# A change to a kernel

A Trainium2 kernel in raw Bass. Each change is traced through the code before it is run; then its result is given, and at the end why.

## The inputs

From the reference program:

~~~python
kernel_name = 'mk_sandwich_d1_jaxref_r8_f3b1ac'
~~~

The reference program's inputs, by name, type and shape:

~~~text
L0_attn_hidden_states: float32 [2, 512, 512]
L0_attn_in_proj_w: float32 [10304, 512]
L0_attn_conv_weight: float32 [6144, 4]
L0_attn_conv_bias: float32 [6144]
L0_attn_dt_bias: float32 [64]
L0_attn_A_log: float32 [64]
L0_attn_D: float32 [64]
L0_attn_norm_weight: float32 [4096]
L0_attn_out_proj_w: float32 [512, 4096]
L0_ffn_gate_q: int32 [1792, 512]
L0_ffn_gate_s: float32 [1792, 4]
L0_ffn_up_q: int32 [1792, 512]
L0_ffn_up_s: float32 [1792, 4]
L0_ffn_down_q: int32 [512, 1792]
L0_ffn_down_s: float32 [512, 14]
~~~

## The kernel

This version passes the check below. Parts that the changes do not touch are left out, as marked.

~~~python
from contextlib import ExitStack
import concourse.bass as bass
from concourse import mybir
F32 = mybir.dt.float32
F32R = mybir.dt.float32r
I32 = mybir.dt.int32
ALU = mybir.AluOpType
ACT = mybir.ActivationFunctionType
P = 128
DM = 512
NB, L = 2, 512
T = NB * L
NH, HD, NS = 64, 64, 128
NG = 8
HG = NH // NG
Q = 128
NC = L // Q
NT = T // Q
KT = DM // P
GW = HG * HD
CT = GW // P
NTILE = 2 + 2 * CT
NCONV = 2 + CT
TAPS = 4
NPAR = NCONV * (TAPS + 1) + 2 * CT
PD, PNW = NCONV * (TAPS + 1), NCONV * (TAPS + 1) + CT
FI = 1792
FT = FI // P
EPS = 1e-5
NU = NB * NG
DT, WE, CUM, DEC = range(4)
TILES = [(True, 0), (True, 1), (True, 2), (False, 0), (True, 3), (True, 4), (True, 5), (False, 1), (False, 2), (False, 3)]
BANKS = [0, 1, 2, 0, 1, 2, 0, 1, 2, 1]
ACC_SLOTS = [k % 2 if conv else None for conv, k in TILES]
ALL_CONV = 7
SLOTS = [([0], [1]), ([2, 3], [4]), ([5], [6, 7]), ([8], [9])]
SPLIT_AT = [1, 1, 2, 2, 3, 3, 4, 4, 5, 5]
AFTER = 2 * NC - 1
def tiles_in_part(p, rounds):
    return [r - p for r in rounds if 0 <= r - p < NT]
def tiles_up_to(n, conv):
    return sum(k == conv for k, _ in TILES[:n])
def last_user(n, same):
    back = [m for m in range(n) if same[m] == same[n]]
    return (back[-1], 0) if back else (max(m for m in range(NTILE) if same[m] == same[n]), 1)
def mixer_and_ffn(nc, x, win, wdt, wo, parg, hpar, consts, gu_q, gu_s, dn_q, dn_s, out):
    cum_dram = nc.dram_tensor("cum_dram", [NH, T], F32, kind="Internal").ap()
    ecum_dram = nc.dram_tensor("ecum_dram", [NH, T], F32, kind="Internal").ap()
    cum_rows = cum_dram.rearrange("(g h) (t i) -> g t h i", g=NG, t=NT)
    ecum_rows = ecum_dram.rearrange("(g k s) (t i) -> g t s k i", g=NG, k=CT, t=NT)
    with ExitStack() as ctx:
        def sem(name):
            return ctx.enter_context(nc.semaphore(name))
        def sb(name, shape, dt, scope=ctx):
            return scope.enter_context(nc.sbuf_tensor(name, shape, dt))
        xT_hi = sb("xT_hi", [P, KT, T], F32R)
        xT_lo = sb("xT_lo", [P, KT, T], F32R)
        oacc = sb("oacc", [P, NT, DM], F32)
# ... lines 59 to 65 left out
        ident, tri, mask4, ones = (con[:, i, :] for i in range(4))
# ... lines 67 to 70 left out
        wo_hi = sb("wo_hi", [P, CT, DM], F32R, mix)
        wo_lo = sb("wo_lo", [P, CT, DM], F32R, mix)
# ... lines 73 to 84 left out
        ysq = sb("ysq", [P, CT * Q], F32, mix)
        zbuf = sb("zbuf", [P, CT, Q], F32, mix)
        z_hi = sb("z_hi", [P, CT, Q], F32R, mix)
        z_lo = sb("z_lo", [P, CT, Q], F32R, mix)
# ... lines 89 to 95 left out
        rms = sb("rms", [P, 2], F32, mix)
# ... lines 97 to 107 left out
        bank = [ctx.enter_context(nc.psum_tensor(f"bank{i}", [P, DM], F32)) for i in range(8)]
        B_OP, B_XT, B_S, B_YD, B_YO = bank[3:8]
# ... lines 110 to 119 left out
        normed, xtp, xt_hi_done, xt_lo_done = (sem(n) for n in ("normed", "xtp", "xt_hi_done", "xt_lo_done"))
        wdt_split, dt_mm, pre_pe, pre_act, pre_dve = (
            sem(n) for n in ("wdt_split", "dt_mm", "pre_pe", "pre_act", "pre_dve"))
        ip_done, tap0, taps, th_done, xc_done = (sem(n) for n in ("ip_done", "tap0", "taps", "th_done", "xc_done"))
# ... lines 124 to 127 left out
        st_done, xt_done, yd_done, yo_done, dh_done, ssq_done, op_done = (
            sem(n) for n in ("st_done", "xt_done", "yd_done", "yo_done", "dh_done", "ssq_done", "op_done"))
        diff_done, e_done, sq_done, z_hi_done = sem("diff_done"), sem("e_done"), sem("sq_done"), sem("z_hi_done")
        sm_done, bt_done, xdt_done, m_done, yl_done, t1_done, y_done, h_done, z_lo_done = (
            sem(n) for n in ("sm_done", "bt_done", "xdt_done", "m_done", "yl_done", "t1_done", "y_done",
                             "h_done", "z_lo_done"))
        ms_done, oacc_done = sem("ms_done"), sem("oacc_done")
        dx_done, xw_done, hd_done, z_done, ysum_half, ysum, r_done = (
            sem(n) for n in ("dx_done", "xw_done", "hd_done", "z_done", "ysum_half", "ysum", "r_done"))
# ... lines 137 to 145 left out
        def wait(eng, s, n):
            if not isinstance(n, int) or n > 0:
                eng.wait_ge(s, n)
        def groups(eng, body):
            body(0)
            with eng.Fori(1, NG - 1) as g:
                body(g)
            body(NG - 1)
        def pairs(eng, body):
            body(0)
            with eng.Fori(1, FT // 2 - 1) as j:
                body(j)
            body(FT // 2 - 1)
        def following(b, c, u, more):
            return (b, c + 1, u) if c < NC - 1 else (1 - b, 0, u + 1) if more else None
        def half(i):
            return slice(i % 2 * DM, (i % 2 + 1) * DM)
        def x2_bank(t):
            return B_XT if t < NC else bank[6 + t % 2]
        def last_group(g):
            return isinstance(g, int) and g == NG - 1
        def steps(g):
            for b in range(NB):
                for c in range(NC):
                    more = not (b == NB - 1 and last_group(g))
                    yield b, c, g * NB + b, (g * NB + b) * NC + c, more, (g + b), 1 - b
        def wait_tile_read(eng, n, u):
            if TILES[n][0]:
                wait(eng, taps, u * NCONV + tiles_up_to(n + 1, True))
            else:
                wait(eng, xc_done, u * NTILE + n + 1)
        def cumb_loads(u, c):
            return u * (NC // 2) + c // 2 + 1
        def ecum_loads(u, c):
            return u + 1 if c == 2 else u * 2 + (c + 1) // 2
        def wait_y(eng, u, q, c):
            if c == 0:
                eng.wait_ge(yl_done, q + 1)
            else:
                eng.wait_ge(y_done, u * (NC - 1) + c)
# ... lines 186 to 197 left out
        def _(sp):
# ... lines 199 to 205 left out
            def load_w(g, n):
                wait(sp, w_hi_done, g * NTILE + n - 1)
                wait(sp, w_lo_done, g * NTILE + n - 1)
                sp.dma_start(w_raw[:, n % 2, :], win[g, :, n, :]).then_inc(s_raw[n % 2], 16)
            def load_wo(g):
                wait(sp, wo_lo_done, g)
                sp.dma_start(wo_raw[:], wo[g]).then_inc(s_woraw, 16)
            def load_cum(g, b, c, u, q):
                t = b * NC + c
                wait(sp, yd_done, q - 1)
                sp.dma_start(cumb[:, c % 2, :, :], cum_rows[g, t].unsqueeze(0).broadcast_to([P, HG, Q])
                             ).then_inc(s_cumb[c % 2], 16)
            def load_ecum(g, b, c, u):
                t = b * NC + c
                if c > 0:
                    wait(sp, y_done, u * (NC - 1) + (0, 0, -1, 1)[c])
                    for par_ in range(2):
                        sp.dma_start(ecum[par_ * HD:(par_ + 1) * HD, c % 2, :, :],
                                     ecum_rows[g, t, par_].unsqueeze(0).broadcast_to([HD, CT, Q])
                                     ).then_inc(s_ecum[c % 2], 16)
# ... lines 226 to 240 left out
            def body(g):
                for b, c, u, q, more, gn, bn in steps(g):
# ... lines 243 to 255 left out
                    elif st == 1:
                        sp.wait_ge(wo_lo_done, NG)
                        for t in range(4):
                            load_x(t)
                    elif st == NC:
                        sp.wait_ge(ip_done, NU * NTILE)
                        load_f(0)
            def load_x(t):
                wait(sp, x2tp, t - 3)
                sp.dma_start(xin[:, t % 4, :], x[t * P:(t + 1) * P, :]).then_inc(s_xin[t % 4], 16)
            def load_f(i):
                wait(sp, f_lo_done, i)
                sp.dma_start(f_q[:], gu_q[i]).then_inc(s_fq, 16)
                sp.dma_start(f_s[:], gu_s[i].unsqueeze(0).broadcast_to([P, 2 * DM])).then_inc(s_fs, 16)
            def load_down(i):
                wait(sp, f_lo_done, FT + max(i - 1, 0))
                w = half(i)
                sp.dma_start(f_q[:, w], dn_q[i]).then_inc(s_down[i % 2], 16)
                sp.dma_start(f_s[:, w], dn_s[i].unsqueeze(0).broadcast_to([P, DM])).then_inc(s_down[i % 2], 16)
            groups(sp, body)
            for t in range(4, NT):
                load_x(t)
            with sp.Fori(1, FT) as i:
                load_f(i)
            for i in range(FT):
                load_down(i)
            for t in range(NT):
                sp.wait_ge(y_out[t % 2], t // 2 + 1)
                sp.dma_start(out[t * P:(t + 1) * P, :], oacc[:, t, :]).then_inc(s_out, 16)
            sp.wait_ge(s_out, 16 * NT)
        @block.tensor
        def _(pe):
            def split_product(o, l_hi, l_lo, r_hi, r_lo, first, final):
                nc.tensor.matmul(o, l_hi, r_hi, start=first, stop=False)
                nc.tensor.matmul(o, l_hi, r_lo, start=False, stop=False)
                return nc.tensor.matmul(o, l_lo, r_hi, start=False, stop=final)
            def project(g, b, n, u):
                k0 = u * NTILE + n
                wait(pe, w_hi_done, g * NTILE + n + 1)
                wait(pe, w_lo_done, g * NTILE + n + 1)
                m, back = last_user(n, BANKS)
                wait_tile_read(pe, m, u - back)
                s = slice(b * L, (b + 1) * L)
                for k in range(KT):
                    last = split_product(bank[BANKS[n]][:], w_hi[:, n, k, :], w_lo[:, n, k, :],
                                         xT_hi[:, k, s], xT_lo[:, k, s], k == 0, k == KT - 1)
                last.then_inc(ip_done, 1)
            def transpose_x(t):
                pe.wait_ge(normed, t + 1)
                wait(pe, xt_lo_done, t - 3)
                for k in range(KT):
                    last = nc.tensor.transpose(bank[4 + t % 4][:, k * P:(k + 1) * P], oacc[:, t, k * P:(k + 1) * P], ident)
                last.then_inc(xtp, 1)
            def dt_product(b):
                pe.wait_ge(xt_lo_done, (b + 1) * NC)
                s = slice(b * L, (b + 1) * L)
                for k in range(KT):
                    last = split_product(bank[3 + b][:], z_hi[:, k, :], z_lo[:, k, :], xT_hi[:, k, s], xT_lo[:, k, s],
                                         k == 0, k == KT - 1)
                last.then_inc(dt_mm, 1)
# ... lines 316 to 326 left out
            def by_tokens(src, o):
                for t in range(NT):
                    last = nc.tensor.transpose(o[:, t * NH:(t + 1) * NH], src[:, t * P:(t + 1) * P], ident[0:NH, 0:NH])
                last.then_inc(pre_pe, 1)
            pe.wait_ge(pre_dve, 6)
            by_tokens(a_h, bank[6])
            pe.wait_ge(pre_dve, 7)
            nc.tensor.matmul(bank[7][:], tri, a_tok, start=True, stop=True).then_inc(pre_pe, 1)
            nc.tensor.matmul(bank[4][:], ones, a_tok, start=True, stop=True).then_inc(pre_pe, 1)
            project(0, 0, 3, 0)
            pe.wait_ge(pre_dve, 8)
# ... lines 338 to 341 left out
            by_tokens(dt_h, bank[3])
            for n in range(4, NTILE - 1):
                project(0, 0, n, 0)
            def sum_squares(q):
                pe.wait_ge(ysum, q + 1)
                wait(pe, oacc_done, q)
                nc.tensor.matmul(B_OP[:, 0:1], ysq[:, 0:Q], ones[:, 0:1], start=True, stop=True).then_inc(ssq_done, 1)
            def out_project(g, q, changes):
                pe.wait_ge(z_hi_done, q + 1)
                pe.wait_ge(z_lo_done, q + 1)
                pe.wait_ge(wo_hi_done, g + 1)
                pe.wait_ge(wo_lo_done, g + 1)
                pe.wait_ge(h_done, changes)
                for k in range(CT):
                    last = split_product(B_OP[:], z_hi[:, k, :], z_lo[:, k, :], wo_hi[:, k, :], wo_lo[:, k, :],
                                         k == 0, k == CT - 1)
                last.then_inc(op_done, 1)
            def by_token(b, c, u, q):
                s = slice(c * Q, (c + 1) * Q)
                pe.wait_ge(xc_done, u * NTILE + ALL_CONV)
                wait(pe, sm_done, q)
                wait(pe, bt_done, q)
                nc.tensor.matmul(B_S[:, 0:Q], xc[:, b, 0, s], xc[:, b, 1, s], start=True, stop=True)
                nc.tensor.transpose(B_S[:, Q:2 * Q], xc[:, b, 0, s], ident).then_inc(st_done, 1)
                wait(pe, xdt_done, q)
                if more_x2 := tiles_in_part(3, [c + NC - 3] if isinstance(u, int) and u == NU - 1 else []):
                    pe.wait_ge(xt_lo_done, NT + more_x2[0] + 1)
                for k in range(CT):
                    last = nc.tensor.transpose(B_XT[:, k * P:(k + 1) * P], xc[:, b, 2 + k, s], ident)
                last.then_inc(xt_done, 1)
            by_token(0, 0, 0, 0)
            project(0, 0, NTILE - 1, 0)
            def body(g):
                for b, c, u, q, more, gn, bn in steps(g):
                    first = isinstance(q, int) and q == 0
                    if not first:
                        sum_squares(q - 1)
                    pe.wait_ge(m_done, q + 1)
                    pe.wait_ge(xdt_done, q + 1)
                    wait(pe, yl_done, q)
                    for h in range(HG):
# ... lines 383 to 386 left out
                    if c > 0:
                        pe.wait_ge(h_done, nd)
                        wait(pe, t1_done, nd - 1)
                        for k in range(CT):
# ... lines 391 to 394 left out
                    if c < NC - 1:
                        pe.wait_ge(xw_done, nd + 1)
                        pe.wait_ge(bt_done, q + 1)
                        wait(pe, ms_done, q)
                        nc.tensor.matmul(B_OP[:], btok[:], xw[:].rearrange("p h d -> p (h d)"),
                                         start=True, stop=True).then_inc(dh_done, 1)
                    if nxt := following(b, c, u, more):
                        by_token(*nxt, q + 1)
                    for n in SLOTS[c][0] if more else []:
                        project(gn, bn, n, u + 1)
                    if last_group(g):
                        for t in tiles_in_part(3, [b * NC + c - 1]):
                            transpose_x2(t, min(q + 2, NU * NC))
                    if not first:
                        if c == NC - 1:
                            pe.wait_ge(ms_done, q)
                        out_project(g if b or c else g - 1, q - 1, u * (NC - 1) + min(c + 1, NC - 1))
                    for n in SLOTS[c][1] if more else []:
                        project(gn, bn, n, u + 1)
            def transpose_x2(t, steps_used):
                pe.wait_ge(x2n_done, t + 1)
                if t < NC:
                    pe.wait_ge(xdt_done, steps_used)
                else:
                    pe.wait_ge(xt_lo_done, NT + t - 1)
                for k in range(KT):
                    last = nc.tensor.transpose(x2_bank(t)[:, k * P:(k + 1) * P], xin[:, t % 4, k * P:(k + 1) * P],
                                               ident)
                last.then_inc(x2tp, 1)
            groups(pe, body)
            sum_squares(NU * NC - 1)
            pe.wait_ge(ms_done, NU * NC)
            out_project(NG - 1, NU * NC - 1, NU * (NC - 1))
            pe.wait_ge(xt_lo_done, NT + NC)
            def pair(j):
                for r in range(2):
                    i = j * 2 + r
                    pe.wait_ge(f_hi_done, i + 1)
                    pe.wait_ge(f_lo_done, i + 1)
                    for b in range(NB):
                        if isinstance(i, int) and i == 0 and b == 1:
                            for t in range(NC, NT):
                                transpose_x2(t, NU * NC)
                            pe.wait_ge(xt_lo_done, 2 * NT)
                        wait(pe, hbuf_done, (i - 2) * NB + b + 1)
                        s = slice(b * L, (b + 1) * L)
                        for m, s_mm in ((0, g_mm), (1, u_mm)):
                            for k in range(KT):
                                w = slice(m * DM + k * P, m * DM + (k + 1) * P)
                                last = split_product(bank[4 * r + 2 * b + m][:], f_hi[:, r, w], f_lo[:, r, w],
                                                     xT_hi[:, k, s], xT_lo[:, k, s], k == 0, k == KT - 1)
                            last.then_inc(s_mm, 1)
            pairs(pe, pair)
            def down(i, t):
                tok = slice(t * P, (t + 1) * P)
                return split_product(bank[t][:], h_hi[:, i, tok], h_lo[:, i, tok], f_hi[:, i % 2, 0:DM],
                                     f_lo[:, i % 2, 0:DM], i == 0, i == FT - 1)
            def wait_down(i):
                pe.wait_ge(h_hi_done, (i + 1) * NB)
                pe.wait_ge(h_lo_done, (i + 1) * NB)
                pe.wait_ge(f_hi_done, FT + i + 1)
                pe.wait_ge(f_lo_done, FT + i + 1)
# ... lines 457 to 469 left out
        def _(act):
            act.wait_ge(s_wdt, 16)
            nc.scalar.activation(z_hi[:], wdt_raw, ACT.Copy).then_inc(wdt_split, 1)
            def split_w(g, n):
                if isinstance(g, int) and g == 0:
                    act.wait_ge(s_raw[n] if n < 2 else s_first[n - 2], 16)
                    src = first_raw[n]
                else:
                    act.wait_ge(s_raw[n % 2], ((g - 1) * (NTILE // 2) + n // 2 + 2) * 16)
                    src = w_raw[:, n % 2, :]
                wait(act, ip_done, ((g - 1) * NB + 1) * NTILE + n + 1)
                nc.scalar.activation(w_hi[:, n, :, :].rearrange("p k c -> p (k c)"), src, ACT.Copy).then_inc(w_hi_done, 1)
# ... lines 482 to 503 left out
            def second_pass(n, u):
                if TILES[n][0]:
                    act.wait_ge(taps, u * NCONV + tiles_up_to(n + 1, True))
                    wait(act, xc_done, u * NTILE + n)
                    nc.scalar.activation(th[:], acc[:, TILES[n][1] % 2, :], ACT.Tanh, scale=0.5).then_inc(th_done, 1)
# ... lines 509 to 517 left out
            def slot(tiles, b, u):
                for n in tiles:
                    if n > 0:
                        second_pass(n - 1, u)
                    first_pass(n, b, u)
# ... lines 523 to 532 left out
            def scale_wo(g):
                act.wait_ge(cpar_done, g * NB + 1)
                act.wait_ge(s_woraw, (g + 1) * 16)
                for k in range(CT):
                    nc.scalar.activation(wo_raw[:, k, :], wo_raw[:, k, :], ACT.Copy,
                                         scale=cpar[:, 0, PNW + k:PNW + k + 1]).then_inc(wo_scaled, 1)
            def decays(b, c, u, q):
                act.wait_ge(s_cumb[c % 2], cumb_loads(u, c) * 16)
                act.wait_ge(cur_done, u + 1)
                for h in range(HG):
                    last = nc.scalar.activation(cumb[:, c % 2, h, :], cumb[:, c % 2, h, :], ACT.Relu, scale=-1.0,
                                                bias=cur[:, b, CUM, c, h:h + 1])
                last.then_inc(diff_done, 1)
                act.wait_ge(diff_done, q + 1)
                nc.scalar.activation(cumb[:, c % 2, :, :], cumb[:, c % 2, :, :], ACT.Exp, scale=-1.0).then_inc(e_done, 1)
# ... lines 548 to 552 left out
            def body(g):
                for b, c, u, q, more, gn, bn in steps(g):
# ... lines 555 to 573 left out
                    if b == 0 and c == 0:
                        wait(act, op_done, q)
                        act.wait_ge(wo_scaled, (g + 1) * CT)
                        nc.scalar.activation(wo_hi[:], wo_raw[:], ACT.Copy).then_inc(wo_hi_done, 1)
                    if not more and c == 1:
                        split_f(0, 0)
            def copy_x2(t):
                act.wait_ge(x2tp, t + 1)
                nc.scalar.activation(xT_hi[:, :, t * P:(t + 1) * P], x2_bank(t)[:].rearrange("p (k i) -> p k i", k=KT),
                                     ACT.Copy).then_inc(xt_hi_done, 1)
            def split_f(i, slot_):
                act.wait_ge(f_w, i + 1)
                wait(act, u_mm, (i - 1) * NB)
                nc.scalar.activation(f_hi[:, slot_, :], f_s[:], ACT.Copy).then_inc(f_hi_done, 1)
            def split_down(i):
                act.wait_ge(f_w, FT + i + 1)
                if i > 1:
                    act.wait_ge(dn_mm, i - 1)
                else:
                    act.wait_ge(u_mm, (FT + i - 1) * NB)
                nc.scalar.activation(f_hi[:, i % 2, 0:DM], f_s[:, half(i)], ACT.Copy).then_inc(f_hi_done, 1)
            groups(act, body)
            for t in range(NC, NT):
                copy_x2(t)
            def pair(j):
                for r in range(2):
                    i = j * 2 + r
                    if isinstance(i, int) and i == FT - 1:
                        split_down(0)
                    else:
                        split_f(i + 1, 1 - r)
                    for b in range(NB):
                        act.wait_ge(g_mm, i * NB + b + 1)
                        wait(act, g_silu, (i - 1) * NB + b + 1)
                        nc.scalar.activation(f_th[:, b, :], bank[4 * r + 2 * b][:], ACT.Tanh, scale=0.5).then_inc(g_th, 1)
                    for b in range(NB):
                        act.wait_ge(hbuf_done, i * NB + b + 1)
                        nc.scalar.activation(h_hi[:, i, b * L:(b + 1) * L], f_th[:, 2 + b, :], ACT.Copy
                                             ).then_inc(h_hi_done, 1)
# ... lines 613 to 621 left out
        def _(pool):
            nc.gpsimd.memset(mhalf[:], -0.5).then_inc(const_set, 1)
            pool.wait_ge(const_set, 1)
            def power(k):
                pool.wait_ge(var_eps, k + 1)
                nc.gpsimd.tensor_tensor(ln_rs[:, k:k + 1], ln_ve[:, k:k + 1], mhalf[:], ALU.pow).then_inc(rstd, 1)
            def split_w(g, n):
                pool.wait_ge(w_hi_done, g * NTILE + n + 1)
                src = first_raw[n] if isinstance(g, int) and g == 0 else w_raw[:, n % 2, :]
                nc.gpsimd.tensor_tensor(w_lo[:, n, :, :].rearrange("p k c -> p (k c)"), src,
                                        w_hi[:, n, :, :].rearrange("p k c -> p (k c)").bitcast(F32), ALU.subtract
                                        ).then_inc(w_lo_done, 1)
# ... lines 634 to 640 left out
            def over(table, b, c):
                return cur[:, b, table, c, :].unsqueeze(2).broadcast_to([P, HG, HD])
            def skip_term(b, c, u, q):
                pool.wait_ge(xc_done, u * NTILE + ALL_CONV)
                pool.wait_ge(cpar_done, u + 1)
                wait(pool, sq_done, q)
                wait(pool, z_done, q)
                nc.gpsimd.tensor_tensor(ybuf[:], xc[:, b, 2:2 + CT, c * Q:(c + 1) * Q],
                                        cpar[:, b, PD:PD + CT].unsqueeze(2).broadcast_to([P, CT, Q]), ALU.mult
                                        ).then_inc(dx_done, 1)
            def state_terms(b, c, u, q):
                nd = u * (NC - 1) + c
                pool.wait_ge(cur_done, u + 1)
                if c < NC - 1:
                    pool.wait_ge(xdt_done, q + 1)
                    wait(pool, dh_done, nd)
                    nc.gpsimd.tensor_tensor(xw[:], xdt[:], over(WE, b, c), ALU.mult).then_inc(xw_done, 1)
                    if c > 0:
                        pool.wait_ge(h_done, nd)
                        nc.gpsimd.tensor_tensor(hdec[:], hst[:], over(DEC, b, c), ALU.mult).then_inc(hd_done, 1)
            def root(q):
                pool.wait_ge(ms_done, q + 1)
                wait(pool, oacc_done, q)
                nc.gpsimd.tensor_tensor(rms[:, 1:2], rms[:, 0:1], mhalf[:], ALU.pow).then_inc(r_done, 1)
            state_terms(0, 0, 0, 0)
            pool.wait_ge(w_lo_done, NTILE)
            skip_term(0, 0, 0, 0)
            def body(g):
                for b, c, u, q, more, gn, bn in steps(g):
                    if not (isinstance(q, int) and q == 0):
                        root(q - 1)
                    wait_y(pool, u, q, c)
                    pool.wait_ge(xc_done, (u + 1) * NTILE)
                    wait(pool, z_hi_done, q)
                    wait(pool, z_lo_done, q)
                    nc.gpsimd.tensor_tensor(zbuf[:], ybuf[:], gate[:, b, :, c * Q:(c + 1) * Q], ALU.mult
                                            ).then_inc(z_done, 1)
                    nxt = following(b, c, u, more)
                    if nxt:
                        state_terms(*nxt, q + 1)
                    pool.wait_ge(sq_done, q + 1)
                    nc.gpsimd.tensor_tensor(ysq[:, 0:2 * Q], ysq[:, 0:2 * Q], ysq[:, 2 * Q:4 * Q], ALU.add
                                            ).then_inc(ysum_half, 1)
                    pool.wait_ge(ysum_half, q + 1)
                    nc.gpsimd.tensor_tensor(ysq[:, 0:Q], ysq[:, 0:Q], ysq[:, Q:2 * Q], ALU.add).then_inc(ysum, 1)
                    if nxt:
                        skip_term(*nxt, q + 1)
                    pool.wait_ge(z_hi_done, q + 1)
                    wait(pool, op_done, q)
                    nc.gpsimd.tensor_tensor(z_lo[:], zbuf[:], z_hi[:].bitcast(F32), ALU.subtract).then_inc(z_lo_done, 1)
                    if b == 0 and c == 0:
                        pool.wait_ge(wo_hi_done, g + 1)
                        nc.gpsimd.tensor_tensor(wo_lo[:], wo_raw[:], wo_hi[:].bitcast(F32), ALU.subtract
                                                ).then_inc(wo_lo_done, 1)
# ... lines 695 to 702 left out
            def powers_x2(r):
                for p in (1, 0):
                    for t in tiles_in_part(p, [r]):
                        power(NT + 2 * t + p)
            def split_f(k, slot_, src):
                w = src.stop - src.start
                pool.wait_ge(f_hi_done, k + 1)
                nc.gpsimd.tensor_tensor(f_lo[:, slot_, 0:w], f_s[:, src], f_hi[:, slot_, 0:w].bitcast(F32), ALU.subtract
                                        ).then_inc(f_lo_done, 1)
            def add_residual(t):
                pool.wait_ge(fin_n, t + 1)
                nc.gpsimd.tensor_tensor(oacc[:, t, :], oacc[:, t, :], f_th[:, 0, :], ALU.add).then_inc(y_out[0], 1)
            groups(pool, body)
            root(NU * NC - 1)
            for r in range(AFTER, NT + 1):
                powers_x2(r)
            with pool.Fori(0, FT // 2 - 1) as j:
                for r in range(2):
                    split_f(j * 2 + r + 1, 1 - r, slice(0, 2 * DM))
            split_f(FT - 1, 1, slice(0, 2 * DM))
            for i in range(FT):
                split_f(FT + i, i % 2, half(i))
            for t in range(NT):
# ... lines 726 to 729 left out
        def _(dve):
            def moments(k, src):
                nc.vector.bn_stats(ln_st[:, k, :], src).then_inc(stats, 1)
                dve.wait_ge(stats, k + 1)
                nc.vector.bn_aggr(ln_mv[:, k, :], ln_st[:, k, :]).then_inc(aggr, 1)
                dve.wait_ge(aggr, k + 1)
                nc.vector.tensor_scalar(ln_ve[:, k:k + 1], ln_mv[:, k, 1:2], EPS, None, ALU.add).then_inc(var_eps, 1)
            def normalize(k, dst, src):
                dve.wait_ge(rstd, k + 1)
                return nc.vector.tensor_scalar(dst, src, ln_mv[:, k, 0:1], ln_rs[:, k:k + 1], ALU.subtract, ALU.mult)
# ... lines 740 to 784 left out
            def second_use(n, b, u):
                conv, k = TILES[n]
                if conv:
                    dve.wait_ge(th_done, u * NTILE + n + 1)
                    wait(dve, dx_done, (u - 1) * NC)
                    wait(dve, yd_done, (u - 1) * NC)
                    wait(dve, yo_done, (u - 1) * (NC - 1))
                    nc.vector.scalar_tensor_tensor(out=xc[:, b, k, :], in0=th[:], scalar=1.0, in1=acc[:, k % 2, :],
                                                   op0=ALU.add, op1=ALU.mult).then_inc(xc_done, 1)
            def slot(tiles, b, u, before_last=None):
                for n in tiles:
                    if n > 0:
                        second_use(n - 1, b, u)
                    if before_last and n == tiles[-1]:
                        before_last()
                    first_use(n, b, u)
# ... lines 801 to 830 left out
            def by_unit(table, b):
                return tab[:, b::NB, table, :, :].rearrange("p g c h -> p c g h")
            def by_token(flat, b):
                return flat[:, b * (DM // 2):(b + 1) * (DM // 2)].rearrange("p (c g h) -> p c g h", c=NC, h=HG)
# ... lines 835 to 858 left out
            dve.wait_ge(pre_act, 7)
            nc.vector.tensor_scalar(ecum_h, ecum_h, 0.5, None, ALU.mult).then_inc(pre_dve, 1)
            slot([4], 0, 0)
            dve.wait_ge(pre_dve, 15)
            copy_params(0, 0, 0)
            nc.vector.memset(oacc[:, NT - 1, :], 0.0).then_inc(pre_step, 1)
            slot(range(5, ALL_CONV + 1), 0, 0)
            dve.wait_ge(pre_step, 4)
            def mean_square(q):
                dve.wait_ge(ssq_done, q + 1)
                wait(dve, r_done, q)
                nc.vector.tensor_scalar(rms[:, 0:1], B_OP[:, 0:1], 1.0 / GW, EPS, ALU.mult, ALU.add
                                        ).then_inc(ms_done, 1)
            def gather_out(g, t, q):
                dve.wait_ge(op_done, q + 1)
                dve.wait_ge(r_done, q + 1)
                if isinstance(g, int) and g == 0:
                    nc.vector.tensor_scalar(oacc[:, t, :], B_OP[:], rms[:, 1:2], None, ALU.mult).then_inc(oacc_done, 1)
                else:
                    nc.vector.scalar_tensor_tensor(out=oacc[:, t, :], in0=B_OP[:], scalar=rms[:, 1:2], in1=oacc[:, t, :],
                                                   op0=ALU.mult, op1=ALU.add).then_inc(oacc_done, 1)
            def matrix(b, c, u, q):
                nd = u * (NC - 1) + c
                dve.wait_ge(st_done, q + 1)
                wait(dve, dh_done, nd)
                nc.vector.tensor_tensor(smask[:], B_S[:, 0:Q], mask4, ALU.mult).then_inc(sm_done, 1)
                nc.vector.tensor_copy(btok[:], B_S[:, Q:2 * Q]).then_inc(bt_done, 1)
                dve.wait_ge(xt_done, q + 1)
                wait(dve, yd_done, q)
                wait(dve, xw_done, nd)
                dve.wait_ge(cur_done, u + 1)
                nc.vector.tensor_tensor(xdt[:], B_XT[:].rearrange("p (h d) -> p h d", h=HG),
                                        cur[:, b, DT, c, :].unsqueeze(2).broadcast_to([P, HG, HD]), ALU.mult
                                        ).then_inc(xdt_done, 1)
                dve.wait_ge(e_done, q + 1)
                dve.wait_ge(sm_done, q + 1)
                nc.vector.tensor_tensor(cumb[:, c % 2, :, :], cumb[:, c % 2, :, :], smask[:].unsqueeze(1).broadcast_to([P, HG, Q]), ALU.mult
                                        ).then_inc(m_done, 1)
            matrix(0, 0, 0, 0)
            slot(range(ALL_CONV + 1, NTILE), 0, 0)
            def body(g):
                for b, c, u, q, more, gn, bn in steps(g):
# ... lines 901 to 906 left out
                    if c > 0:
                        dve.wait_ge(yo_done, nd)
                        dve.wait_ge(s_ecum[c % 2], ecum_loads(u, c) * 32)
                        nc.vector.tensor_tensor(ecum[:, c % 2, :, :], B_YO[:].rearrange("p (k i) -> p k i", k=CT),
                                                ecum[:, c % 2, :, :], ALU.mult).then_inc(t1_done, 1)
                        dve.wait_ge(yl_done, q + 1)
                        dve.wait_ge(t1_done, nd)
                        nc.vector.tensor_tensor(ybuf[:], ybuf[:], ecum[:, c % 2, :, :], ALU.add).then_inc(y_done, 1)
                    if c < NC - 1:
                        dve.wait_ge(dh_done, nd + 1)
                        hflat = hst[:].rearrange("p h d -> p (h d)")
                        if c == 0:
                            wait(dve, yo_done, u * (NC - 1))
                            nc.vector.tensor_copy(hflat, B_OP[:]).then_inc(h_done, 1)
                        else:
                            dve.wait_ge(hd_done, u * (NC - 2) + c)
                            nc.vector.tensor_tensor(hflat, B_OP[:], hdec[:].rearrange("p h d -> p (h d)"), ALU.add
                                                    ).then_inc(h_done, 1)
                    if nxt := following(b, c, u, more):
                        matrix(*nxt, q + 1)
# ... lines 927 to 929 left out
                        dve.wait_ge(s_scr, 32)
                    slot(SLOTS[c][0] if more else [], bn, u + 1)
                    if last_group(g):
                        for p in (3, 2, 1):
                            for t in tiles_in_part(p, [b * NC + c - 1]):
                                x2_part(p, t)
                    if not first:
                        gather_out(g if b or c else g - 1, (b * NC + c - 1) % NT, q - 1)
                    if last_group(g):
                        for t in tiles_in_part(0, [b * NC + c - 1]):
                            x2_part(0, t)
                    if more:
                        slot(SLOTS[c][1], bn, u + 1, lambda: mean_square(q))
                    else:
                        mean_square(q)
                        if c == 1:
                            dequant(0)
            def x2_part(p, t):
                k = NT + 2 * t
                if p == 0:
                    dve.wait_ge(oacc_done, NU * NC - NT + t + 1)
                    moments(k, oacc[:, t, :])
                elif p == 1:
                    normalize(k, oacc[:, t, :], oacc[:, t, :]).then_inc(ln1, 1)
                    dve.wait_ge(ln1, t + 1)
                    dve.wait_ge(s_xin[t % 4], (t // 4 + 1) * 16)
                    nc.vector.tensor_tensor(oacc[:, t, :], oacc[:, t, :], xin[:, t % 4, :], ALU.add).then_inc(x2_done, 1)
                    dve.wait_ge(x2_done, t + 1)
                    moments(k + 1, oacc[:, t, :])
                elif p == 2:
                    normalize(k + 1, xin[:, t % 4, :], oacc[:, t, :]).then_inc(x2n_done, 1)
                else:
                    dve.wait_ge(xt_hi_done, NT + t + 1)
                    sl = slice(t * P, (t + 1) * P)
                    nc.vector.tensor_tensor(xT_lo[:, :, sl], x2_bank(t)[:].rearrange("p (k i) -> p k i", k=KT),
                                            xT_hi[:, :, sl].bitcast(F32), ALU.subtract).then_inc(xt_lo_done, 1)
            def dequant(i):
                dve.wait_ge(s_fq, (i + 1) * 16)
                dve.wait_ge(s_fs, (i + 1) * 16)
                nc.vector.tensor_tensor(f_s[:], f_q[:], f_s[:], ALU.mult).then_inc(f_w, 1)
            def dequant_down(i):
                dve.wait_ge(s_down[i % 2], (i // 2 + 1) * 32)
                nc.vector.scalar_tensor_tensor(out=f_s[:, half(i)], in0=f_q[:, half(i)], scalar=0.5, in1=f_s[:, half(i)],
                                               op0=ALU.mult, op1=ALU.mult).then_inc(f_w, 1)
            groups(dve, body)
            gather_out(NG - 1, NT - 1, NU * NC - 1)
            for r in range(AFTER, NT + 3):
                for p in (3, 2, 1, 0):
                    for t in tiles_in_part(p, [r]):
                        x2_part(p, t)
            def pair(j):
                for r in range(2):
                    i = j * 2 + r
                    if isinstance(i, int) and i == FT - 1:
                        dequant_down(0)
                    else:
                        dequant(i + 1)
                    for b in range(NB):
                        n = i * NB + b
                        hb = f_th[:, 2 + b, :]
                        dve.wait_ge(g_th, n + 1)
                        wait(dve, h_hi_done, (i - 1) * NB + b + 1)
                        wait(dve, h_lo_done, (i - 1) * NB + b + 1)
                        nc.vector.scalar_tensor_tensor(out=hb, in0=f_th[:, b, :], scalar=1.0,
                                                       in1=bank[4 * r + 2 * b][:], op0=ALU.add, op1=ALU.mult
                                                       ).then_inc(g_silu, 1)
                        dve.wait_ge(u_mm, n + 1)
                        dve.wait_ge(g_silu, n + 1)
                        nc.vector.tensor_tensor(hb, bank[4 * r + 2 * b + 1][:], hb, ALU.mult).then_inc(hbuf_done, 1)
                        dve.wait_ge(h_hi_done, n + 1)
                        hs = (slice(None), i, slice(b * L, (b + 1) * L))
                        nc.vector.tensor_tensor(h_lo[hs], hb, h_hi[hs].bitcast(F32), ALU.subtract).then_inc(h_lo_done, 1)
# ... lines 1002 to 1004 left out
            def shift(t):
                k = 3 * NT + t
                dve.wait_ge(rstd, k + 1)
                nc.vector.scalar_tensor_tensor(out=ln_sh[:, t:t + 1], in0=ln_mv[:, k, 0:1], scalar=-1.0, in1=ln_rs[:, k:k + 1],
                                               op0=ALU.mult, op1=ALU.mult).then_inc(shift_done, 1)
            def add_residual(t):
                dve.wait_ge(fin_n, t + 1)
                nc.vector.tensor_tensor(oacc[:, t, :], oacc[:, t, :], f_th[:, 1, :], ALU.add).then_inc(y_out[1], 1)
# ... lines 1013 to 1027 left out
    def tiles(rows, n):
        return rows.reshape(NG, n, P, KT, P).transpose(0, 4, 1, 3, 2)
# ... lines 1030 to 1038 left out
    def by_partition(v, n):
        return v.reshape(NG, n, P, -1).transpose(2, 0, 1, 3).reshape(P, NG, -1)
# ... lines 1041 to 1062 left out
def kernel(**inputs):
# ... lines 1064 to 1068 left out
    for name, v in lay_out({k: np.asarray(v) for k, v in inputs.items()}).items():
        v = np.ascontiguousarray(v)
        arrays[f"in_{name}"] = v
        args[name] = nc.dram_tensor(f"in_{name}", v.shape, mybir.dt.from_np(v.dtype), kind="ExternalInput").ap()
    out = nc.dram_tensor("out_0", (T, DM), F32, kind="ExternalOutput").ap()
# ... lines 1074 to 1077 left out
~~~

## The check

Each version is built for the chip and then run in the instruction-level simulator with its race detector on. The run must end, and the outputs must be finite and agree with the reference within bounds. A version can fail by a data race, a semaphore race, a deadlock, NaN or inf, wrong values, a read of memory that it has not written, or a refusal by the build. The simulator fills memory that was never written with NaN and refuses most reads of bytes that still belong to an earlier tile.

## Change 1, to the kernel above

~~~diff
--- before.py
+++ after.py
@@ -160,6 +160,10 @@
             return (b, c + 1, u) if c < NC - 1 else (1 - b, 0, u + 1) if more else None
         def half(i):
             return slice(i % 2 * DM, (i % 2 + 1) * DM)
+        def in_last_unit(q):
+            return isinstance(q, int) and q >= (NU - 1) * NC
+        def ssq_bank(q):
+            return bank[0] if in_last_unit(q) else B_OP
         def x2_bank(t):
             return B_XT if t < NC else bank[6 + t % 2]
         def last_group(g):
@@ -274,8 +278,10 @@
                 sp.dma_start(f_s[:, w], dn_s[i].unsqueeze(0).broadcast_to([P, DM])).then_inc(s_down[i % 2], 16)
             groups(sp, body)
             for t in range(4, NT):
+                if t == 6:
+                    load_f(1)
                 load_x(t)
-            with sp.Fori(1, FT) as i:
+            with sp.Fori(2, FT) as i:
                 load_f(i)
             for i in range(FT):
                 load_down(i)
@@ -344,8 +350,9 @@
                 project(0, 0, n, 0)
             def sum_squares(q):
                 pe.wait_ge(ysum, q + 1)
-                wait(pe, oacc_done, q)
-                nc.tensor.matmul(B_OP[:, 0:1], ysq[:, 0:Q], ones[:, 0:1], start=True, stop=True).then_inc(ssq_done, 1)
+                if not in_last_unit(q):
+                    wait(pe, oacc_done, q)
+                nc.tensor.matmul(ssq_bank(q)[:, 0:1], ysq[:, 0:Q], ones[:, 0:1], start=True, stop=True).then_inc(ssq_done, 1)
             def out_project(g, q, changes):
                 pe.wait_ge(z_hi_done, q + 1)
                 pe.wait_ge(z_lo_done, q + 1)
@@ -406,7 +413,7 @@
                         for t in tiles_in_part(3, [b * NC + c - 1]):
                             transpose_x2(t, min(q + 2, NU * NC))
                     if not first:
-                        if c == NC - 1:
+                        if c == NC - 1 and more:
                             pe.wait_ge(ms_done, q)
                         out_project(g if b or c else g - 1, q - 1, u * (NC - 1) + min(c + 1, NC - 1))
                     for n in SLOTS[c][1] if more else []:
@@ -423,9 +430,12 @@
                 last.then_inc(x2tp, 1)
             groups(pe, body)
             sum_squares(NU * NC - 1)
+            transpose_x2(NC, NU * NC)
+            pe.wait_ge(oacc_done, NU * NC - 1)
+            out_project(NG - 1, NU * NC - 1, NU * (NC - 1))
+            transpose_x2(NC + 1, NU * NC)
+            pe.wait_ge(xt_lo_done, NT + NC)
             pe.wait_ge(ms_done, NU * NC)
-            out_project(NG - 1, NU * NC - 1, NU * (NC - 1))
-            pe.wait_ge(xt_lo_done, NT + NC)
             def pair(j):
                 for r in range(2):
                     i = j * 2 + r
@@ -433,7 +443,7 @@
                     pe.wait_ge(f_lo_done, i + 1)
                     for b in range(NB):
                         if isinstance(i, int) and i == 0 and b == 1:
-                            for t in range(NC, NT):
+                            for t in range(NC + 2, NT):
                                 transpose_x2(t, NU * NC)
                             pe.wait_ge(xt_lo_done, 2 * NT)
                         wait(pe, hbuf_done, (i - 2) * NB + b + 1)
@@ -593,6 +603,7 @@
                     act.wait_ge(u_mm, (FT + i - 1) * NB)
                 nc.scalar.activation(f_hi[:, i % 2, 0:DM], f_s[:, half(i)], ACT.Copy).then_inc(f_hi_done, 1)
             groups(act, body)
+            split_f(1, 1)
             for t in range(NC, NT):
                 copy_x2(t)
             def pair(j):
@@ -600,7 +611,7 @@
                     i = j * 2 + r
                     if isinstance(i, int) and i == FT - 1:
                         split_down(0)
-                    else:
+                    elif not (isinstance(i, int) and i == 0):
                         split_f(i + 1, 1 - r)
                     for b in range(NB):
                         act.wait_ge(g_mm, i * NB + b + 1)
@@ -676,14 +687,13 @@
                     nc.gpsimd.tensor_tensor(zbuf[:], ybuf[:], gate[:, b, :, c * Q:(c + 1) * Q], ALU.mult
                                             ).then_inc(z_done, 1)
                     nxt = following(b, c, u, more)
-                    if nxt:
-                        state_terms(*nxt, q + 1)
                     pool.wait_ge(sq_done, q + 1)
                     nc.gpsimd.tensor_tensor(ysq[:, 0:2 * Q], ysq[:, 0:2 * Q], ysq[:, 2 * Q:4 * Q], ALU.add
                                             ).then_inc(ysum_half, 1)
                     pool.wait_ge(ysum_half, q + 1)
                     nc.gpsimd.tensor_tensor(ysq[:, 0:Q], ysq[:, 0:Q], ysq[:, Q:2 * Q], ALU.add).then_inc(ysum, 1)
                     if nxt:
+                        state_terms(*nxt, q + 1)
                         skip_term(*nxt, q + 1)
                     pool.wait_ge(z_hi_done, q + 1)
                     wait(pool, op_done, q)
@@ -714,12 +724,12 @@
                 nc.gpsimd.tensor_tensor(oacc[:, t, :], oacc[:, t, :], f_th[:, 0, :], ALU.add).then_inc(y_out[0], 1)
             groups(pool, body)
             root(NU * NC - 1)
+            split_f(1, 1, slice(0, 2 * DM))
             for r in range(AFTER, NT + 1):
                 powers_x2(r)
-            with pool.Fori(0, FT // 2 - 1) as j:
+            with pool.Fori(1, FT // 2) as j:
                 for r in range(2):
-                    split_f(j * 2 + r + 1, 1 - r, slice(0, 2 * DM))
-            split_f(FT - 1, 1, slice(0, 2 * DM))
+                    split_f(j * 2 + r, r, slice(0, 2 * DM))
             for i in range(FT):
                 split_f(FT + i, i % 2, half(i))
             for t in range(NT):
@@ -867,7 +877,7 @@
             def mean_square(q):
                 dve.wait_ge(ssq_done, q + 1)
                 wait(dve, r_done, q)
-                nc.vector.tensor_scalar(rms[:, 0:1], B_OP[:, 0:1], 1.0 / GW, EPS, ALU.mult, ALU.add
+                nc.vector.tensor_scalar(rms[:, 0:1], ssq_bank(q)[:, 0:1], 1.0 / GW, EPS, ALU.mult, ALU.add
                                         ).then_inc(ms_done, 1)
             def gather_out(g, t, q):
                 dve.wait_ge(op_done, q + 1)
@@ -930,20 +940,22 @@
                         dve.wait_ge(s_scr, 32)
                     slot(SLOTS[c][0] if more else [], bn, u + 1)
                     if last_group(g):
-                        for p in (3, 2, 1):
+                        for p in (3, 2):
                             for t in tiles_in_part(p, [b * NC + c - 1]):
                                 x2_part(p, t)
                     if not first:
                         gather_out(g if b or c else g - 1, (b * NC + c - 1) % NT, q - 1)
                     if last_group(g):
+                        for t in tiles_in_part(1, [b * NC + c - 1]):
+                            x2_part(1, t)
+                        if not more:
+                            mean_square(q)
                         for t in tiles_in_part(0, [b * NC + c - 1]):
                             x2_part(0, t)
                     if more:
                         slot(SLOTS[c][1], bn, u + 1, lambda: mean_square(q))
-                    else:
-                        mean_square(q)
-                        if c == 1:
-                            dequant(0)
+                    elif c == 1:
+                        dequant(0)
             def x2_part(p, t):
                 k = NT + 2 * t
                 if p == 0:
@@ -972,17 +984,24 @@
                 nc.vector.scalar_tensor_tensor(out=f_s[:, half(i)], in0=f_q[:, half(i)], scalar=0.5, in1=f_s[:, half(i)],
                                                op0=ALU.mult, op1=ALU.mult).then_inc(f_w, 1)
             groups(dve, body)
+            dequant(1)
+            x2_part(2, NT - 3)
+            x2_part(1, NT - 2)
             gather_out(NG - 1, NT - 1, NU * NC - 1)
-            for r in range(AFTER, NT + 3):
-                for p in (3, 2, 1, 0):
-                    for t in tiles_in_part(p, [r]):
-                        x2_part(p, t)
+            x2_part(0, NT - 1)
+            x2_part(3, NT - 4)
+            x2_part(2, NT - 2)
+            x2_part(1, NT - 1)
+            x2_part(3, NT - 3)
+            x2_part(2, NT - 1)
+            x2_part(3, NT - 2)
+            x2_part(3, NT - 1)
             def pair(j):
                 for r in range(2):
                     i = j * 2 + r
                     if isinstance(i, int) and i == FT - 1:
                         dequant_down(0)
-                    else:
+                    elif not (isinstance(i, int) and i == 0):
                         dequant(i + 1)
                     for b in range(NB):
                         n = i * NB + b
~~~

### Trace

1. The hunks in diff order.
 - Helpers `in_last_unit`, `ssq_bank`: `bank[0]` or `B_OP` (bank 3).
 - SP: `load_f(1)` moves between `load_x(5)` and `load_x(6)`; the loop starts at 2.
 - PE `sum_squares`: bank choice; `oacc_done` wait dropped in the last unit.
 - PE body: `ms_done` wait before `out_project` only if `more`.
 - PE tail: `transpose_x2(4)`, a wait on `oacc_done`, `out_project`, `transpose_x2(5)`, then the waits on `xt_lo_done` and `ms_done`; the later transposes start at 6.
 - ACT: `split_f(1, 1)` before the copies; pair 0 skips it.
 - Pool: `state_terms` after `ysum`; `split_f(1,1)` early; loop renumbered.
 - DVE: `mean_square` bank; `x2_part(1)` after `gather_out`, `mean_square` before `x2_part(0)` in the last unit; tail unrolled with `dequant(1)` in front.

2. Sizes: NB=2, NC=4, NG=8, NU=16, so q runs 0 to 63, with the last unit q=60..63. NT=8, FT=14. `groups` calls `body(NG - 1)` with a Python int, so `isinstance(q, int)` holds there; in the `Fori` trips q is no int and `B_OP` is kept; in `body(0)` q is at most 7. PE and DVE pick the same bank for every q: 59 gives `B_OP`, 60 gives `bank[0]`.

3. Is `bank[0]` free at `sum_squares(60)`? Tiles 0, 3 and 6 use it. The matmul waits `ysum` 61; Pool at step 60 passed `pool.wait_ge(xc_done, (u + 1) * NTILE)`, so all tiles of unit 15 have been read. With `more` false no later projection runs. Next, may `sum_squares(61)` overwrite the column before `mean_square(60)` reads it? `ysum` 62 follows Pool's `root(60)` at step 61, which waits `ms_done` 61. Ordered. Pair 0 writes `bank[0]` after `pe.wait_ge(ms_done, NU * NC)`. That bank is sound.

4. The two removed PE waits also guarded `B_OP`, which `out_project` still writes. Each `out_project(q-1)` at step q must follow the DVE read of the previous product, `gather_out(q-2)`, whose completion is `oacc_done` q-1. Formerly `sum_squares(q-1)` waited exactly `oacc_done` q-1. Does something else now provide it?
 - Step 60 (c=0): `sum_squares(59)` is not in the last unit, so it waits `oacc_done` 59. Covered.
 - Step 61 (c=1): the dh matmul into `B_OP` has `wait(pe, ms_done, q)`, ms_done 61. DVE at step 60 issues `gather_out(59)` and then `mean_square(60)`. The VectorE queue is strict FIFO, and a held-order finish is shown by the increment after it in that queue; the chain reaches `gather_out(59)`.
 - Step 62 (c=2): same, ms_done 62 comes after `gather_out(60)`.
 - Step 63 (c=3): `if c < NC - 1` is false, so there is no dh matmul and no `ms_done` wait there; `if c == NC - 1 and more` is false, so that wait is gone; `sum_squares(62)` skips `oacc_done` 62.

5. Step 63 needs care, so every PE wait before `out_project(7, 62, 48)` is listed against DVE's step 62. DVE's order at step 62 is: the yl work, t1 (`t1_done` 47), `y_done`, `h_done` 48, `matrix` for q=63 (sm, bt, xdt 64, `m_done` 64), the unprinted lines 927-929, x2 parts 3 and 2, then `gather_out(7, 5, 61)` giving `oacc_done` 62, then x2 part 1, `mean_square(62)`, part 0.
 - `ysum` 63: Pool step 62. Its `root(61)` waits `ms_done` 62 and `oacc_done` 61, both from DVE step 61 or earlier. Then y_done, xc_done, z_hi/z_lo, sq_done. None is `oacc_done` 62.
 - `m_done` 64, `xdt_done` 64, `yl_done` 63: all issued before `gather_out(61)`.
 - `h_done` 48, `t1_done` 47: before it.
 - `by_token` is not called: `following(1, 3, 15, False)` is None.
 - `transpose_x2(3)`, since r=6 gives t=3: waits `x2n_done` 4, set by `x2_part(2, 3)` at r=5, which is step 62, just before `gather_out(61)`; and xdt_done 64.
 - `z_hi_done` 63 and `z_lo_done` 63: Pool's z_lo waits `op_done` 62, which says PE finished the product, not that DVE read it.
 - `wo_hi_done` 8, `wo_lo_done` 8: from step 56.
 None reaches `gather_out(61)`.

6. Could an unprinted line close it? Pool's lines 695-702 come after `z_lo` and its `wo_lo` block in the body, so whatever waits stand there are behind z_lo_done 63. ACT's lines 555-573 and PE's 383-386 and 391-394 are partly unseen; the printed counterparts concern squares, z copies, and B_YD and B_YO products. The diff leaves them alone, and the base needed no `oacc_done` 62 in them because `sum_squares` carried it. An unseen wait is possible but nothing printed points to one.

7. What happens concretely: `gather_out(61)` reads all 512 columns of `B_OP` with `in0=B_OP[:]`, while `out_project(62)` starts with `start=first` into `B_OP[:]`. On PE the transpose waiting on `x2n_done` 4 is released just as DVE moves to `gather_out(61)`, and `out_project(62)` follows right behind four transposes. So they can overlap even in time. The Trainium skill's PSUM page says that TensorE writing and VectorE reading one bank and quadrant together is a collision that the hardware does not arbitrate. The tail contains `pe.wait_ge(oacc_done, NU * NC - 1)` for `out_project(63)`, the very guard that step 63's body lacks for 62.

8. Does the PE tail deadlock before that? `transpose_x2(4)` waits x2n_done 5 (DVE step 63, r=6) and xt_lo_done 11 (t=2, step 62). Met. Its bank 6 is `B_YD`; `ysum` 64 comes after yl of q=63. `out_project(63)` needs oacc_done 63, from `gather_out(62)` in step 63. `transpose_x2(5)` needs `x2_part(2, 5)`, which comes before `gather_out(63)` in the DVE tail, and xt_lo_done 12, from `x2_part(3, 3)` in step 63. No cycle.

9. `dequant(1)` chain: s_fq 32 comes from `load_f(1)`, which needs f_lo_done 1 and SP past `load_x(5)` (x2tp 2). Pool's split for 0 lies in unprinted lines but the base already ran it before its loop began at 1. ACT `split_f(1,1)` needs f_w 2; Pool's `split_f(1,1)` needs f_hi_done 2. Slot 1 has no earlier reader. Pool's loop covers j=1..6, that is 2 to 13; SP covers 2 to 13. Counts agree.

10. DVE moment order: part 1 of t=r-1 gives k=NT+2r-1, then part 0 of t=r gives k=NT+2r. Tail: 21 (part 1 of 6), 22 (part 0 of 7), 23 (part 1 of 7); Pool's `powers_x2(7)` and `(8)` take 21, 22, 23. `x2_part(3)` runs t=4, 5, 6, 7 in order. `mean_square(63)` before `x2_part(0, 6)` needs ssq 64, which PE issues after step 63 without needing that part. Nothing stalls.

11. Pool's `state_terms` shift: PE's dh at q+1 needs `xw_done`, which now follows `ysum` q+1. `sq_done` q+1 depends on y of step q, which needs no xw of q+1; DVE's `matrix` waits `xw_done` nd, from an earlier step. This closes.

12. Weighing: one fault stands. At q=63 PE overwrites bank 3 with nothing ordering it after DVE's `gather_out(61)`. A race detector should report an unordered PSUM read and write. If the timing hit, wrong values could also follow, but the race is met first. The remaining doubt is an unseen ACT wait.

Verdict before the run: it fails with a data race (chance of passing: 12 in 100).

### Result

The version failed with a data race.

~~~text
PsumBankConflict: PSUM bank conflict (core 0): PE WRITE(bank3) and the earlier DVE READ(bank3) both use PSUM bank 3, partitions 0-31, and nothing orders them: the earlier instruction is DVE instruction #99 and engine PE is only synchronized with DVE instructions through #98.
Prior Instruction I-5980 : DVE TensorCopy wait:S[dh_done]>=1 out=[dt.float32@hst_set:[[512, 128], [1, 512]]] in=[dt.float32@bank3_set:[[512, 128], [1, 512]]]  update:S[h_done]++1
Current Instruction I-822 :  PE Matmult wait:S[ysum]>=1 out=[dt.float32@bank3_set:[[512, 128], [1, 1]]] in=[dt.float32@con_set+384:[[512, 128], [1, 1]], dt.float32@ysq_set:[[512, 128], [1, 128]]] start_tensor_calc=True stop_tensor_calc=True tile_size=(128, 128) tile_position=(0, 0)  update:S[ssq_done]++1
~~~

## Trying a fix

The message is about `sum_squares(0)`, not the trace's step 63. The PE matmul waiting for `ysum` 1 writes `B_OP`. DVE #99 is `tensor_copy(hflat, B_OP[:])`, which raises `h_done` to 1; PE knows DVE only through #98. In the base, Pool ran `state_terms(0, 1, 0, 1)`, with its wait for `h_done` 1, before producing `ysum` 1. Moving `state_terms` behind `ysum` removed that order, and PE's own `h_done` wait follows `sum_squares`. At step c > 0 the missing count is `u * (NC - 1) + c`; at c = 0 the preceding `out_project` already waited for the last read. A PE wait keeps Pool's earlier `ysum`. Steps 4 and 5 of the trace hold for a second gap: at q=63 `out_project` lacks `oacc_done` 62, so that wait is supplied as well.

~~~diff
--- before.py
+++ after.py
@@ -383,4 +383,6 @@
                     first = isinstance(q, int) and q == 0
                     if not first:
+                        if c > 0 and more:
+                            pe.wait_ge(h_done, u * (NC - 1) + c)
                         sum_squares(q - 1)
                     pe.wait_ge(m_done, q + 1)
@@ -414,6 +416,9 @@
                             transpose_x2(t, min(q + 2, NU * NC))
                     if not first:
-                        if c == NC - 1 and more:
-                            pe.wait_ge(ms_done, q)
+                        if c == NC - 1:
+                            if more:
+                                pe.wait_ge(ms_done, q)
+                            else:
+                                pe.wait_ge(oacc_done, q - 1)
                         out_project(g if b or c else g - 1, q - 1, u * (NC - 1) + min(c + 1, NC - 1))
                     for n in SLOTS[c][1] if more else []:
~~~

The first wait puts each `B_OP` column write after DVE's read of the previous state product; the last unit uses `bank[0]` and needs none. The second puts `out_project(62)` after `gather_out(61)`. Neither closes a cycle: DVE reaches `h_done` of step q-1 without step q, and `gather_out(61)` needs only `op_done` 62 and `r_done` 62. The remaining risk is an order that a left-out line took from the old place of `state_terms`, or a fault in the reordered tail. Chance of passing: 83 in 100.

The patched version passed the check.

The run confirms that the two added waits together pass, though not on a chip; it tested neither alone. The first orders the reported pair. Corrected: "At step c > 0 the missing count is" claims too much. Only q = 0 lacked the order: later, outside the last unit, `oacc_done` q already implies it, so the wait adds nothing there. The second gives up PE running ahead of `gather_out(61)`. The change's other parts stay.

## Why change 1 failed

What protected the first step was a chain through a third engine: Pool's `state_terms` waited before Pool raised `ysum`, and PE inherited that. `wait(pe, oacc_done, q)` does not replace it there, because `wait` skips a count of 0. For q=1 to 59, `oacc_done` q comes from `gather_out(q-1)`, which stands after the state update of the same step in DVE's queue. From q=60 the column lies in `bank[0]`.

For the second gap the rule is that a completed product, `op_done`, shows PE's write and not DVE's read. At q=63 `oacc_done` 62 shows that read, and so does `ms_done` 63, which DVE raises after it. The base waited for both before `out_project(62)`, the first in `sum_squares(62)`, and the change drops both waits.

The Trainium skill's PSUM page says that PE writing and VectorE reading one bank and quadrant at once raises `PSUM_COLLISION` without arbitration, so a run on a chip would end with that error whenever the two overlap (not run).

The trace in hindsight. It reached the outcome by another cause: the trace named `out_project(62)` against `gather_out(61)`, while the message names the state copy of step 0 against `sum_squares(0)`.

Step 11 is incomplete: its "This closes." holds against a deadlock, but the step does not ask which orders the move removes. Step 12 is false: "one fault stands"; the reported one stands too, and it comes at the start of the run, not at q=63.

Step 5's own race follows from the printed waits, but no run reported it. Step 6 leaves it open on left-out lines, and the results do not settle it: the patched version adds the `oacc_done` wait for it together with the other, so it was never run without that wait once the first fault was gone.

To carry over. When a block with waits is moved past a semaphore increment, list which waits that increment used to imply for other engines, and test the first trip, where a helper such as `wait` skips a count of 0.
